# A change to a kernel

A Trainium2 kernel in Tile. Each change is traced through the code before it is run; then its result is given, and at the end why.

## The inputs

From the reference program:

~~~python
kernel_name = 'mk_macaron_d1_jaxref_r4_8deaf8'
~~~

The reference program's inputs, by name, type and shape:

~~~text
L0_attn_h: float32 [2, 2048, 256]
L0_attn_down_w: float32 [64, 256]
L0_attn_up_w: float32 [256, 64]
L0_attn_conv_w: float32 [3, 64, 4]
L0_attn_conv_b: float32 [3, 64]
L0_attn_Wr_w: float32 [3, 64, 64]
L0_attn_Wr_b: float32 [3, 64]
L0_attn_Wi_w: float32 [3, 64, 64]
L0_attn_Wi_b: float32 [3, 64]
L0_attn_log_a: float32 [3, 64]
L0_attn_out_w: float32 [3, 64, 64]
L0_attn_norm_w: float32 [3, 64]
L0_ffn_Wr: float32 [256, 8]
L0_ffn_br: float32 [8]
L0_ffn_ln_g: float32 [256]
L0_ffn_ln_b: float32 [256]
L0_ffn_W1: float32 [8, 256, 1024]
L0_ffn_b1: float32 [8, 1024]
L0_ffn_W2: float32 [8, 1024, 256]
L0_ffn_b2: float32 [8, 256]
~~~

## The kernel

This version passes the check below. Parts that the changes do not touch are left out, as marked.

~~~python
from contextlib import ExitStack
import concourse.bass as bass
import concourse.tile as tile
from concourse import mybir
from concourse._compat import with_exitstack
F32 = mybir.dt.float32
BF16 = mybir.dt.bfloat16
I32 = mybir.dt.int32
AF = mybir.ActivationFunctionType
ALU = mybir.AluOpType
AX = mybir.AxisListType
PSUM = bass.MemoryType.PSUM
DRAM = bass.MemoryType.DRAM
P = 128
B, L, D = 2, 2048, 256
T = B * L
NT = T // P
G = 4
NG = NT // G
C = D // P
EPS = 1e-5
E, F = 8, 1024
FC = F // P
TS = 256
SN = TS // P
GT = G * P // B
NJ = (T + E * (TS - 1)) // TS
NS = NJ * TS
CH = 64
NL, KC = 3, 4
W1ROW = C * F + FC
W2ROW = FC * D + D
NH = NS // P
XA = 260
X_M, X_S, X_G = 256, 258, 259
FAR = 2 * T
GONE = 2 * E * P
SHIFT = TS.bit_length() - 1
C_ID, C_TRI, C_ONE, C_BLK, C_RST, C_DESC, C_EV, C_P = 0, 128, 256, 384, 386, 426, 434, 435
C_IO, C_TI = 436, 436 + 128
C_N = C_TI + NT
P_G, P_B, P_WR, P_BR = 0, 2, 4, 20
P_CW, P_CB, P_RB, P_IB, P_LA, P_NW = 28, 40, 43, 46, 49, 52
P_N = 55
def opened_by(n):
    return min(NJ, (n + E * (TS - 1)) // TS)
def filled_by(n):
    return max(0, -(-(n - E * (TS - 1)) // TS)) if n < T else NJ
@with_exitstack
def macaron_kernel(
    ctx: ExitStack,
    tc: tile.TileContext,
    x_in: bass.AP,
    w1_rows: bass.AP,
    w2_rows: bass.AP,
    consts: bass.AP,
    params: bass.AP,
    down: bass.AP,
    up: bass.AP,
    rec: bass.AP,
    out: bass.AP,
):
    nc = tc.nc
    cpool = ctx.enter_context(tc.tile_pool(name="const", bufs=1))
    xpool = ctx.enter_context(tc.tile_pool(name="x", bufs=3))
    lpool = ctx.enter_context(tc.tile_pool(name="ln", bufs=1))
    tpool = ctx.enter_context(tc.tile_pool(name="tmp", bufs=1))
    wp = ctx.enter_context(tc.tile_pool(name="w", bufs=2))
    hp = ctx.enter_context(tc.tile_pool(name="h", bufs=2))
    psum = ctx.enter_context(tc.tile_pool(name="ps", bufs=1, space=PSUM))
    dpool = ctx.enter_context(tc.tile_pool(name="slots", bufs=1, space=DRAM))
    BANKS = {"ph": 3, "py": 1, "c0": 2, "c1": 2}
    def bank(tag, shape, name):
        return psum.tile(shape, F32, tag=tag, name=name, bufs=BANKS[tag])
    cst = cpool.tile([P, C_N], F32, tag="cst", name="cst")
    par = cpool.tile([P, P_N], F32, tag="par", name="par")
    nc.scalar.dma_start(out=cst, in_=consts)
    nc.scalar.dma_start(out=par, in_=params)
    def load_group(dst, src, g):
        for b in range(B):
            r0 = b * L + g * GT
            n0 = b * GT // P
            nc.sync.dma_start(
                out=dst[:, n0 : n0 + GT // P, 0 : src.shape[1]],
                in_=src[r0 : r0 + GT, :].rearrange("(n p) d -> p n d", p=P),
            )
    def store_group(dst, src, g):
        made = []
        for b in range(B):
            r0 = b * L + g * GT
            n0 = b * GT // P
            made.append(
                nc.sync.dma_start(
                    out=dst[r0 : r0 + GT, :].rearrange("(n p) d -> p n d", p=P),
                    in_=src[:, n0 : n0 + GT // P, :],
                )
            )
        return made
    def group_tile():
        return xpool.tile([P, G, XA], F32, tag="xg", name="xg")
    ident = cst[:, C_ID : C_ID + P]
    ones = cst[:, C_ONE : C_ONE + P]
    iota = cst[:, C_IO : C_IO + P]
    zero_one = cst[:, C_RST : C_RST + E * (1 + G)]
    power = cpool.tile([P, 2 * G], F32, tag="power", name="power")
    nc.vector.memset(power, -0.5)
    tri_b = cpool.tile([P, P], BF16, tag="tri_b", name="tri_b")
    nc.vector.tensor_copy(tri_b, cst[:, C_TRI : C_TRI + P])
    ones_b = cpool.tile([P, P], BF16, tag="ones_b", name="ones_b")
    nc.vector.memset(ones_b, 1.0)
    xa = [dpool.tile([T, XA], F32, tag=f"xa{k}", name=f"xa{k}") for k in range(2)]
    x1 = dpool.tile([T, 2 * D], F32, tag="x1", name="x1")
    XB = 3
    xes = []
    for i in range(XB):
        xe = cpool.tile([P, SN, XA], F32, tag=f"xe{i}", name=f"xe{i}")
        nc.gpsimd.memset(xe, 0.0)
        xes.append(xe)
    wr_c = cpool.tile([P, C, E], F32, tag="wr_c", name="wr_c")
    pm = bank("c0", [P, E], "pm_c")
    for c in range(C):
        nc.tensor.matmul(
# ... lines 123 to 128 left out
    class Lane:
        def __init__(self, g):
            self.lane = g % 2
        def tile(self, shape, name, dt=F32, bufs=None):
            few = 2 if len(shape) > 1 and shape[-1] * (shape[-2] if len(shape) > 2 else 1) <= 64 else 1
            return lpool.tile(shape, dt, tag=f"{name}_{self.lane}", name=name, bufs=bufs or few)
        def bank(self, shape, name):
            return bank(f"c{self.lane}", shape, name)
    def transposed(src, both, lane):
        uT = lane.tile([P, C, G * P], "uT")
        for c in range(C):
            tp = lane.bank([P, G * P], "tp")
            for n in range(G):
                nc.tensor.transpose(tp[:, n * P : (n + 1) * P], src[:, n, c * P : (c + 1) * P], ident)
            if c == 0 or not both:
                nc.scalar.copy(uT[:, c, :], tp)
            else:
                nc.vector.tensor_copy(uT[:, c, :], tp)
        return uT
    def small(shape, name, dt=F32):
        return tpool.tile(shape, dt, tag=name, name=name)
    class Route:
        def __init__(self, k, by_fill):
            self.k = k
            self.by_fill = by_fill
            self.stores = []
            self.idx, self.wrow = [], []
            self.sum = None
            self.before = self.group_state()
            for v in self.before[:4]:
                nc.gpsimd.memset(v[:, :, 0], 0.0)
            for v in self.before[4:]:
                nc.gpsimd.memset(v, 0.0)
        def group_state(self):
            st = [
                lpool.tile([P, E, 1 + G], dt, tag=name, name=name, bufs=4)
                for name, dt in (("oh", BF16), ("tiles", I32), ("fills", I32), ("at", F32))
            ]
            for name in ("number", "number_f"):
                st.append(lpool.tile([P, 1], F32, tag=name, name=name, bufs=4))
            return st
        def rank_bank(self, lane, shape, name):
            return lane.bank(shape, name) if self.k else bank("ph", shape, name)
        def add(self, g, xg):
            lane = Lane(g)
            st = lane.tile([P, G, 6], "st")
            for n in range(G):
                nc.vector.bn_stats(out=st[:, n, :], in_=xg[:, n, 0:D])
                nc.vector.bn_aggr(out=xg[:, n, X_M : X_M + 2], in_=st[:, n, :])
            ve = lane.tile([P, 2, G], "ve")
            var = xg[:, :, X_M + 1]
            nc.vector.tensor_scalar(ve[:, 0, :], var, EPS, None, ALU.add)
            nc.vector.tensor_scalar(ve[:, 1, :], var, 1.0 + EPS, EPS * EPS, ALU.mult, ALU.add)
            rs = lane.tile([P, 2, G], "rs")
            nc.gpsimd.tensor_tensor(rs, ve, power.rearrange("p (a n) -> p a n", n=G), ALU.pow)
            nc.gpsimd.tensor_copy(xg[:, :, X_S], rs[:, 1, :])
            xT = transposed(xg, False, lane)
            pl = lane.bank([E, G * P], "pl")
            for c in range(C):
                nc.tensor.matmul(pl, lhsT=wr_c[:, c, :], rhs=xT[:, c, :], start=(c == 0), stop=(c == C - 1))
            lT = lane.tile([E, G * P], "lT")
            nc.scalar.copy(lT, pl)
# ... lines 191 to 193 left out
            def tile4(name):
                return lane.tile([P, G, E], name)
            def each(v):
                return v[:, :, None].to_broadcast([P, G, E])
# ... lines 198 to 202 left out
            m = lane.tile([P, 3, G], "m")
# ... lines 204 to 224 left out
            nc.vector.tensor_tensor(mine.rearrange("p e i -> p i e"), eq, each(m[:, 2, :]), ALU.is_equal)
            def flat(v):
                return v.rearrange("p e i -> p (e i)")
            def wide(name, dt=F32):
                return lane.tile([P, E, G], name, dt)
            sums = lane.tile([P, E, 1 + G], "sums", BF16)
            nc.vector.tensor_tensor_scan(flat(sums), zero_one, flat(oh), 0.0, ALU.mult, ALU.add)
            nc.gpsimd.tensor_copy(after[0][:, :, 0], sums[:, :, G])
            rk = self.rank_bank(lane, [P, 2, E, G], "rk")
            nc.tensor.matmul(rk[:, 0], lhsT=ones_b, rhs=sums[:, :, 1 : 1 + G], start=True, stop=True)
            nc.tensor.matmul(rk[:, 1], lhsT=ones_b, rhs=sums[:, :, 0:G], start=True, stop=False)
            nc.tensor.matmul(rk[:, 1], lhsT=tri_b, rhs=mine, start=False, stop=True)
            full = wide("full", I32)
            nc.vector.tensor_scalar(full, rk[:, 0], float(TS - 1), None, ALU.add)
            now = tiles[:, :, 1 : 1 + G]
            nc.vector.tensor_scalar(now, full, SHIFT, None, ALU.arith_shift_right)
            nc.gpsimd.tensor_copy(after[1][:, :, 0], tiles[:, :, G])
            opened = lane.tile([P, G, E], "opened")
            nc.vector.tensor_tensor(opened.rearrange("p i e -> p e i"), now, tiles[:, :, 0:G], ALU.subtract)
            count = lane.tile([P, G, E], "count")
# ... lines 245 to 256 left out
            new = lane.tile([P, E, 1 + G], "new")
# ... lines 258 to 265 left out
            back, step = wide("back"), wide("step")
            nc.vector.tensor_tensor(back, new[:, :, 0:G], new[:, :, 1 : 1 + G], ALU.subtract)
            nc.vector.tensor_tensor(step, back, old, ALU.mult)
            nc.vector.tensor_tensor(step, step, new[:, :, 1 : 1 + G], ALU.add)
            nc.vector.tensor_tensor(step, step, th, ALU.subtract)
            nc.vector.scalar_tensor_tensor(step, step, float(TS), place, ALU.mult, ALU.add)
            nc.vector.tensor_tensor(step, step, mine, ALU.mult)
            slot_f = lane.tile([P, G], "slot_f")
            nc.vector.tensor_reduce(slot_f, step.rearrange("p e i -> p i e"), AX.X, ALU.add)
            slot = lane.tile([P, 3, G], "slot", I32)
            nc.vector.tensor_scalar(slot[:, 0, :], slot_f, -float(TS), None, ALU.add)
            nc.vector.tensor_scalar(slot[:, 1, :], slot[:, 0, :], P - 1, None, ALU.bitwise_and)
            nc.vector.tensor_scalar(slot[:, 2, :], slot[:, 0, :], 7, None, ALU.arith_shift_right)
            lh = lane.tile([P, 2, G], "lh")
            nc.vector.tensor_copy(lh, slot[:, 1:3, :])
            col = lane.tile([P, G, 2, NH], "col", BF16)
            hit = lane.tile([P, G, NH], "hit", BF16)
            nc.vector.tensor_tensor(
                hit,
                lh[:, 1, :, None].to_broadcast([P, G, NH]),
                iota[:, None, 0:NH].to_broadcast([P, G, NH]),
                ALU.is_equal,
            )
            nc.vector.tensor_tensor(
                col[:, :, 0, :],
                hit,
                cst[:, C_TI + g * G : C_TI + (g + 1) * G, None].to_broadcast([P, G, NH]),
                ALU.mult,
            )
            nc.vector.tensor_scalar(col[:, :, 1, :], hit, cst[:, C_P : C_P + 1], None, ALU.mult)
            pairs = lane.tile([P, 2, 1 + G, E], "pairs")
            n = G * E
            if not self.by_fill:
                nc.gpsimd.tensor_copy(pairs[:, 0, 0:G, :], at[:, :, 1 : 1 + G].rearrange("p e i -> p i e"))
            else:
# ... lines 301 to 305 left out
                filled = lane.tile([P, 1 + G, E], "filled")
# ... lines 307 to 312 left out
                turn = lane.tile([P, 1 + G, E], "turn")
# ... lines 314 to 331 left out
                )
                slots_of = pairs[:, 1, 0:G, :].rearrange("p i e -> p e i")
                nc.vector.tensor_tensor(slots_of, opened.rearrange("p i e -> p e i"), back, ALU.mult)
                nc.vector.tensor_tensor(slots_of, slots_of, new[:, :, 1 : 1 + G], ALU.add)
            kinds = 2 if self.by_fill else 1
            pt = self.rank_bank(lane, [(1 + G) * E, 2], "pt")
            for a in range(kinds):
                nc.tensor.matmul(
                    pt[0:n, a : a + 1],
# ... lines 341 to 345 left out
            of_pair = lane.tile([(1 + G) * E, 2], "of_pair")
            nc.vector.tensor_scalar(of_pair[0:n, 0:kinds], pt[0:n, 0:kinds], 1.0 / P, None, ALU.mult)
            by_turn = lane.tile([(1 + G) * E, 2, NJ], "by_turn")
            for a, v in ((0, cst[0:n, C_EV : C_EV + 1]), (1, of_pair[0:n, 1:2]))[0:kinds]:
                nc.vector.tensor_scalar(
                    by_turn[0:n, a, :], iota[0:n, 1 : 1 + NJ], of_pair[0:n, 0:1], v, ALU.is_equal, ALU.mult
                )
            got = self.rank_bank(lane, [P, 2 * NH + 2 * NJ], "got")
            for i in range(G):
                row = lane.tile([P, P], "row", BF16, 4)
                nc.vector.tensor_scalar(row, iota, lh[:, 0, i : i + 1], None, ALU.is_equal)
                nc.tensor.matmul(
                    got[:, 0 : 2 * NH],
                    lhsT=row,
                    rhs=col[:, i, :, :].rearrange("p a b -> p (a b)"),
                    start=(i == 0),
                    stop=(i == G - 1),
                )
            nc.tensor.matmul(
                got[:, 2 * NH : 2 * NH + kinds * NJ],
                lhsT=ones[0:n, :],
                rhs=by_turn[0:n, 0:kinds, :].rearrange("p a j -> p (a j)"),
                start=True,
                stop=True,
            )
            before = self.sum
            self.sum = cpool.tile([P, 2 * NH + 2 * NJ], F32, tag=f"sum{g % 2}", name="sum")
            cols = slice(0, 2 * NH + kinds * NJ)
            if g == 0:
                nc.vector.tensor_copy(self.sum[:, cols], got[:, cols])
            else:
                nc.vector.tensor_tensor(self.sum[:, cols], before[:, cols], got[:, cols], ALU.add)
            self.pi = self.sum[:, 0 : 2 * NH].rearrange("p (a c) -> p a c", a=2)
            self.turns = self.sum[:, 2 * NH :].rearrange("p (a j) -> p a j", a=2)
        def ready(self, upto, group):
            j0 = len(self.idx)
            n = upto - j0
            if n <= 0:
                return
            def part(shape, name, dt=F32):
                return cpool.tile(shape, dt, tag=f"{name}{self.k}_{j0}", name=name)
            wrow = part([P, n], "wrow", I32)
            nc.vector.tensor_scalar(
                wrow, self.turns[:, 0, j0:upto], cst[:, C_P : C_P + 1], float(GONE), ALU.add, ALU.add
            )
            idx = part([P, n, SN], "idx", I32)
            token = small([P, NJ, SN], "token")
            flat = token.rearrange("p j h -> p (j h)")
            nc.vector.tensor_scalar(flat, self.pi[:, 0, :], float(P), None, ALU.mult)
            nc.vector.tensor_tensor(flat, flat, self.pi[:, 1, :], ALU.add)
            if not self.by_fill:
                nc.vector.tensor_scalar(idx, token, float(FAR), None, ALU.add)
            else:
                mine = small([P, NJ, NJ], "mine")[:, 0:n, :]
                nc.vector.tensor_tensor(
                    mine,
                    self.turns[:, 1, j0:upto, None].to_broadcast([P, n, NJ]),
                    iota[:, None, 1 : 1 + NJ].to_broadcast([P, n, NJ]),
                    ALU.is_equal,
                )
                got = small([P, SN, NJ], "got")[:, :, 0:n]
                for h in range(SN):
                    its = small([P, NJ, NJ], f"its{h}")[:, 0:n, :]
                    nc.vector.tensor_tensor(
                        its, mine, token[:, None, :, h].to_broadcast([P, n, NJ]), ALU.mult
                    )
                    nc.vector.tensor_reduce(got[:, h, :], its, AX.X, ALU.add)
                nc.vector.tensor_scalar(idx.rearrange("p j h -> p h j"), got, float(FAR), None, ALU.add)
            for j in range(n):
                self.idx.append((idx[:, j, :], group))
                self.wrow.append(wrow[:, j : j + 1])
    def gathered(r, j):
        xe = xes[j % XB]
        idx, group = r.idx[j]
        for n in range(SN):
            got = nc.gpsimd.indirect_dma_start(
                out=xe[:, n, :],
                out_offset=None,
                in_=xa[r.k][:],
                in_offset=bass.IndirectOffsetOnAxis(ap=idx[:, n : n + 1], axis=0),
                bounds_check=T - 1,
                oob_is_err=False,
            )
            for later in r.stores[group + 1 :]:
                for store in later:
                    tc.declare_no_dep(got.ins, store.ins, reason="other rows")
        w1 = wp.tile([P, W1ROW], F32, tag="w1", name="w1")
        w2 = wp.tile([P, W2ROW], F32, tag="w2", name="w2")
        for w, rows in ((w1, w1_rows), (w2, w2_rows)):
            nc.gpsimd.indirect_dma_start(
                out=w[:],
                out_offset=None,
                in_=rows,
                in_offset=bass.IndirectOffsetOnAxis(ap=r.wrow[j], axis=0),
                bounds_check=E * P - 1,
                oob_is_err=False,
            )
        z = hp.tile([P, SN, D], F32, tag="z", name="z")
        for n in range(SN):
            nc.vector.tensor_scalar(
                z[:, n, :],
                xe[:, n, 0:D],
                xe[:, n, X_M : X_M + 1],
                xe[:, n, X_S : X_S + 1],
                ALU.subtract,
                ALU.mult,
            )
        tp = bank("ph", [P, C, TS], "tpe")
        for c in range(C):
            for n in range(SN):
                nc.tensor.transpose(tp[:, c, n * P : (n + 1) * P], z[:, n, c * P : (c + 1) * P], ident)
        xT = hp.tile([P, C, TS], F32, tag="xT", name="xT")
        for c in range(C):
            nc.vector.tensor_scalar(
                xT[:, c, :],
                tp[:, c, :],
                par[:, P_G + c : P_G + c + 1],
                par[:, P_B + c : P_B + c + 1],
                ALU.mult,
                ALU.add,
            )
        return xe, xT, w1, w2
    def expert_tile(r, j, tile_in, dst, normed, ahead):
        W = 2 * D if normed else D
        xe, xT, w1, w2 = tile_in
        hT = hp.tile([P, FC, TS], F32, tag="hT", name="hT")
        for f2 in range(FC // 2):
            ph = bank("ph", [P, 2, TS], "ph")
            for q in range(2):
                f = 2 * f2 + q
                for c in range(C):
                    nc.tensor.matmul(
                        ph[:, q, :],
                        lhsT=w1[:, c * F + f * P : c * F + (f + 1) * P],
                        rhs=xT[:, c, :],
                        start=(c == 0),
                        stop=(c == C - 1),
                    )
            for q in range(2):
                f = 2 * f2 + q
                b1 = w1[:, C * F + f : C * F + f + 1]
                if f2 % 2 == 0:
                    nc.scalar.activation(hT[:, f, :], ph[:, q, :], AF.Relu, bias=b1)
                else:
                    nc.vector.tensor_scalar(hT[:, f, :], ph[:, q, :], b1, 0.0, ALU.add, ALU.max)
        made = ahead()
        py = bank("py", [P, SN, D], "py")
        for n in range(SN):
            for f in range(FC):
                nc.tensor.matmul(
                    py[:, n, :],
                    lhsT=hT[:, f, n * P : (n + 1) * P],
                    rhs=w2[:, f * D : (f + 1) * D],
                    start=(f == 0),
                    stop=(f == FC - 1),
                )
        ye = hp.tile([P, SN, 2 * D], F32, tag="ye", name="ye")
        nc.vector.tensor_tensor(
            ye[:, :, 0:D], py, w2[:, None, FC * D : FC * D + D].to_broadcast([P, SN, D]), ALU.add
        )
        for n in range(SN):
            nc.vector.scalar_tensor_tensor(
                ye[:, n, 0:D], ye[:, n, 0:D], xe[:, n, X_G : X_G + 1], xe[:, n, 0:D], ALU.mult, ALU.add
            )
        if normed:
            st = hp.tile([P, SN, 6], F32, tag="st", name="st")
            mv = hp.tile([P, SN, 2], F32, tag="mv", name="mv")
            for n in range(SN):
                nc.vector.bn_stats(out=st[:, n, :], in_=ye[:, n, 0:D])
                nc.vector.bn_aggr(out=mv[:, n, :], in_=st[:, n, :])
            ve = hp.tile([P, SN], F32, tag="ve", name="ve")
            nc.vector.tensor_scalar(ve, mv[:, :, 1], EPS, None, ALU.add)
            rs = hp.tile([P, SN], F32, tag="rs", name="rs")
            nc.gpsimd.tensor_tensor(rs, ve, power[:, 0:SN], ALU.pow)
            for n in range(SN):
                nc.vector.tensor_scalar(
                    ye[:, n, D:W], ye[:, n, 0:D], mv[:, n, 0:1], rs[:, n : n + 1], ALU.subtract, ALU.mult
                )
        for n in range(SN):
            nc.gpsimd.indirect_dma_start(
                out=dst,
                out_offset=bass.IndirectOffsetOnAxis(ap=r.idx[j][0][:, n : n + 1], axis=0),
                in_=ye[:, n, 0:W],
                in_offset=None,
                bounds_check=T - 1,
                oob_is_err=False,
            )
        return made
    first = Route(0, False)
    for g in range(NG):
        xg = group_tile()
        load_group(xg, x_in, g)
        first.add(g, xg)
    first.ready(NJ, NG - 1)
    down_sb = cpool.tile([P, C, CH], F32, tag="down", name="down_sb")
    up_sb = cpool.tile([P, D], F32, tag="up", name="up_sb")
    rec_sb = cpool.tile([P, NL, 3, P], F32, tag="rec", name="rec_sb")
    nc.sync.dma_start(out=down_sb, in_=down)
    nc.sync.dma_start(out=up_sb, in_=up)
    nc.sync.dma_start(out=rec_sb, in_=rec)
    la = par[:, P_LA : P_LA + NL]
    def channel(name, n=NL):
        return cpool.tile([P, n], F32, tag=name, name=name)
# ... lines 549 to 551 left out
    nc.scalar.activation(w, av, AF.Exp, scale=-1.0)
# ... lines 553 to 569 left out
    PAD = KC - 1
    tails = []
    state = []
    for l in range(NL):
        tl = cpool.tile([P, PAD], F32, tag=f"tail{l}", name=f"tail{l}")
        nc.gpsimd.memset(tl, 0.0)
        tails.append(tl)
        h = cpool.tile([P, 1], F32, tag=f"state{l}", name=f"state{l}")
        nc.gpsimd.memset(h, 0.0)
        state.append(h)
    CT = GT // P
    class Chunk(Lane):
        def __init__(self, g):
            super().__init__(g)
            self.g = g
        def big(self, name):
            return self.tile([P, GT], name)
        def inputs(self, l):
            xb = self.tile([P, PAD + GT], f"xb{l}")
            nc.gpsimd.tensor_copy(xb[:, 0:PAD], tails[l])
            return xb
        def keep(self, l):
            nc.gpsimd.tensor_copy(tails[l], self.xb[:, GT : GT + PAD])
        def down(self):
            self.xb = self.inputs(0)
            self.xu = self.tile([P, G, 2 * D], "xu")
            load_group(self.xu, x1[:], self.g)
            uT = transposed(self.xu[:, :, D : 2 * D], True, self)
            pd = self.bank([P, GT], "pd")
            for b in range(B):
                half = slice(b * CH, (b + 1) * CH)
                for c in range(C):
                    nc.tensor.matmul(
                        pd[half, :],
                        lhsT=down_sb[:, c, :],
                        rhs=uT[:, c, b * GT : (b + 1) * GT],
                        start=(c == 0),
                        stop=(c == C - 1),
                    )
            nc.scalar.copy(self.xb[:, PAD : PAD + GT], pd)
            self.keep(0)
        def layer(self, l):
            def col(at):
                return par[:, at + l : at + l + 1]
            def cw(k):
                return par[:, P_CW + l * KC + k : P_CW + l * KC + k + 1]
# ... lines 616 to 656 left out
            ms = self.tile([P, CT, B], "ms")
            nc.vector.tensor_scalar(ms, pss, 1e-6, None, ALU.add)
            nc.vector.reciprocal(ms, ms)
            if l == NL - 1:
                rms = self.tile([P, CT, B], "rms")
# ... lines 662 to 686 left out
            wide = self.tile([P, CT, B, CH], "wide")
# ... lines 688 to 695 left out
            self.keep(l + 1)
    def expert_tiles(r, dst, normed):
        ready = gathered(r, 0)
        for j in range(NJ):
            ready = expert_tile(
                r, j, ready, dst, normed, lambda: gathered(r, j + 1) if j + 1 < NJ else None
            )
            yield
    second = Route(1, True)
    early = min(g for g in range(NG) if filled_by((g + 1) * G * P) > 0) + 1
    for b in range(B):
        rows = slice(b * L + early * GT, (b + 1) * L)
        nc.sync.dma_start(out=xa[1][rows, :], in_=xa[0][rows, :])
    done = 0
    tiles = expert_tiles(first, x1[:], True)
    for g in range(NG):
        upto = opened_by((g + 1) * G * P)
        for _ in range(done, upto):
            next(tiles)
        done = upto
        chunk = Chunk(g)
        chunk.down()
        for l in range(NL):
            chunk.layer(l)
        second.ready(filled_by((g + 1) * G * P), g)
    for _ in expert_tiles(second, out, False):
        pass
def _laid_out(i):
    import numpy as np
    i = {k: np.asarray(v) for k, v in i.items()}
    def a(name):
        return i["L0_" + name]
    def rows(w):
        e, k, m = w.shape
        return w.reshape(e, k // P, P, m).transpose(0, 2, 1, 3).reshape(e, P, -1)
    b1 = a("ffn_b1").reshape(E, FC, P).transpose(0, 2, 1)
    b2 = np.broadcast_to(a("ffn_b2")[:, None, :], (E, P, D))
    w1_rows = np.concatenate([rows(a("ffn_W1")), b1], axis=2).reshape(E * P, W1ROW)
    w2_rows = np.concatenate([rows(a("ffn_W2")), b2], axis=2).reshape(E * P, W2ROW)
    def chan(v):
        v = v.reshape(NL, CH, -1).transpose(1, 0, 2).reshape(CH, -1)
        return np.concatenate([v] * B, axis=0)
    params = np.concatenate(
        [
            a("ffn_ln_g").reshape(C, P).T,
            a("ffn_ln_b").reshape(C, P).T,
            a("ffn_Wr").reshape(C, P, E).transpose(1, 0, 2).reshape(P, C * E),
            np.broadcast_to(a("ffn_br")[None, :], (P, E)),
            chan(a("attn_conv_w")),
            chan(a("attn_conv_b")),
            chan(a("attn_Wr_b")),
            chan(a("attn_Wi_b")),
            chan(a("attn_log_a")),
            chan(a("attn_norm_w")),
        ],
        axis=1,
    )
    down = a("attn_down_w").T.reshape(C, P, CH).transpose(1, 0, 2)
    up = np.concatenate([a("attn_up_w").T] * B, axis=0)
    rec = np.zeros((P, NL, 3, P), np.float32)
    for k, name in enumerate(("attn_Wr_w", "attn_Wi_w", "attn_out_w")):
        for b in range(B):
            half = slice(b * CH, (b + 1) * CH)
            rec[half, :, k, half] = a(name).transpose(2, 0, 1)
    consts = np.zeros((P, C_N), np.float32)
    p = np.arange(P)
    consts[:, C_ID : C_ID + P] = np.eye(P)
    consts[:, C_TRI : C_TRI + P] = p[:, None] < p[None, :]
    consts[:, C_ONE : C_ONE + P] = 1.0
    consts[:, C_BLK : C_BLK + B] = (p[:, None] // CH == np.arange(B)[None, :]) / CH
    consts[:, C_RST : C_RST + E * (1 + G)] = np.arange(E * (1 + G)) % (1 + G) != 0
    consts[:, C_DESC : C_DESC + E] = E - np.arange(E)
    consts[:, C_EV] = p % E * P - GONE
    consts[:, C_P] = p
    consts[:, C_IO : C_IO + P] = p
    t = np.arange(NT)
    consts[:, C_TI : C_TI + NT] = t // 2 % B * (NT // B) + t // G * 2 + t % 2 - 2 * NT
    return {
        "x_in": a("attn_h").reshape(T, D),
        "w1_rows": w1_rows,
        "w2_rows": w2_rows,
        "consts": consts,
        "params": params,
        "down": down,
        "up": up,
        "rec": rec,
    }
def kernel(**inputs):
# ... lines 784 to 788 left out
    for name, v in _laid_out(inputs).items():
        v = np.ascontiguousarray(v)
        arrays[f"{name}_dram"] = v
        args.append(
            nc.dram_tensor(f"{name}_dram", v.shape, mybir.dt.from_np(v.dtype), kind="ExternalInput").ap()
        )
    args.append(nc.dram_tensor("out_dram", (T, D), F32, kind="ExternalOutput").ap())
# ... lines 796 to 800 left out
~~~

## The check

Each version is built for the chip and then run in the instruction-level simulator with its race detector on. The run must end, and the outputs must be finite and agree with the reference within bounds. A version can fail by a data race, a semaphore race, a deadlock, NaN or inf, wrong values, a read of memory that it has not written, or a refusal by the build. The simulator fills memory that was never written with NaN and refuses most reads of bytes that still belong to an earlier tile. Tile gives a tile its slot at its first write; tiles of one tag take their slots in the order in which the code first writes them, while other ready work may be reordered; a deadlock over slots is found when the kernel is built.

## Change 1, to the kernel above

~~~diff
--- before.py
+++ after.py
@@ -21,21 +21,17 @@
 EPS = 1e-5
 E, F = 8, 1024
 FC = F // P
-TS = 256
-SN = TS // P
 GT = G * P // B
-NJ = (T + E * (TS - 1)) // TS
-NS = NJ * TS
+NJ = (T + E * (P - 1)) // P
 CH = 64
 NL, KC = 3, 4
-W1ROW = C * F + FC
-W2ROW = FC * D + D
-NH = NS // P
-XA = 260
-X_M, X_S, X_G = 256, 258, 259
+W1ROW = C * F + FC + D
+W2ROW = FC * D
+XA = 259
+X_M, X_S, X_G = 256, 257, 258
 FAR = 2 * T
 GONE = 2 * E * P
-SHIFT = TS.bit_length() - 1
+SHIFT = P.bit_length() - 1
 C_ID, C_TRI, C_ONE, C_BLK, C_RST, C_DESC, C_EV, C_P = 0, 128, 256, 384, 386, 426, 434, 435
 C_IO, C_TI = 436, 436 + 128
 C_N = C_TI + NT
@@ -43,16 +39,18 @@
 P_CW, P_CB, P_RB, P_IB, P_LA, P_NW = 28, 40, 43, 46, 49, 52
 P_N = 55
 def opened_by(n):
-    return min(NJ, (n + E * (TS - 1)) // TS)
+    return min(NJ, (n + E * (P - 1)) // P)
 def filled_by(n):
-    return max(0, -(-(n - E * (TS - 1)) // TS)) if n < T else NJ
+    return max(0, -(-(n - E * (P - 1)) // P)) if n < T else NJ
+OWN = 4
+EARLY = filled_by((NG - 1) * G * P)
 @with_exitstack
 def macaron_kernel(
     ctx: ExitStack,
     tc: tile.TileContext,
     x_in: bass.AP,
     w1_rows: bass.AP,
-    w2_rows: bass.AP,
+    w2: bass.AP,
     consts: bass.AP,
     params: bass.AP,
     down: bass.AP,
@@ -110,10 +108,10 @@
     nc.vector.memset(ones_b, 1.0)
     xa = [dpool.tile([T, XA], F32, tag=f"xa{k}", name=f"xa{k}") for k in range(2)]
     x1 = dpool.tile([T, 2 * D], F32, tag="x1", name="x1")
-    XB = 3
+    XB = 4
     xes = []
     for i in range(XB):
-        xe = cpool.tile([P, SN, XA], F32, tag=f"xe{i}", name=f"xe{i}")
+        xe = cpool.tile([P, XA], F32, tag=f"xe{i}", name=f"xe{i}")
         nc.gpsimd.memset(xe, 0.0)
         xes.append(xe)
     wr_c = cpool.tile([P, C, E], F32, tag="wr_c", name="wr_c")
@@ -152,7 +150,7 @@
             self.k = k
             self.by_fill = by_fill
             self.stores = []
-            self.idx, self.wrow = [], []
+            self.idx, self.wrow, self.w2at, self.w2 = [], [], [], []
             self.sum = None
             self.before = self.group_state()
             for v in self.before[:4]:
@@ -171,17 +169,18 @@
             return lane.bank(shape, name) if self.k else bank("ph", shape, name)
         def add(self, g, xg):
             lane = Lane(g)
-            st = lane.tile([P, G, 6], "st")
+            st, mv = lane.tile([P, G, 6], "st"), lane.tile([P, G, 2], "mv")
             for n in range(G):
                 nc.vector.bn_stats(out=st[:, n, :], in_=xg[:, n, 0:D])
-                nc.vector.bn_aggr(out=xg[:, n, X_M : X_M + 2], in_=st[:, n, :])
+                nc.vector.bn_aggr(out=mv[:, n, :], in_=st[:, n, :])
             ve = lane.tile([P, 2, G], "ve")
-            var = xg[:, :, X_M + 1]
+            var = mv[:, :, 1]
             nc.vector.tensor_scalar(ve[:, 0, :], var, EPS, None, ALU.add)
             nc.vector.tensor_scalar(ve[:, 1, :], var, 1.0 + EPS, EPS * EPS, ALU.mult, ALU.add)
             rs = lane.tile([P, 2, G], "rs")
             nc.gpsimd.tensor_tensor(rs, ve, power.rearrange("p (a n) -> p a n", n=G), ALU.pow)
             nc.gpsimd.tensor_copy(xg[:, :, X_S], rs[:, 1, :])
+            nc.vector.scalar_tensor_tensor(xg[:, :, X_M], mv[:, :, 0], -1.0, rs[:, 1, :], ALU.mult, ALU.mult)
             xT = transposed(xg, False, lane)
             pl = lane.bank([E, G * P], "pl")
             for c in range(C):
@@ -235,7 +234,7 @@
             nc.tensor.matmul(rk[:, 1], lhsT=ones_b, rhs=sums[:, :, 0:G], start=True, stop=False)
             nc.tensor.matmul(rk[:, 1], lhsT=tri_b, rhs=mine, start=False, stop=True)
             full = wide("full", I32)
-            nc.vector.tensor_scalar(full, rk[:, 0], float(TS - 1), None, ALU.add)
+            nc.vector.tensor_scalar(full, rk[:, 0], float(P - 1), None, ALU.add)
             now = tiles[:, :, 1 : 1 + G]
             nc.vector.tensor_scalar(now, full, SHIFT, None, ALU.arith_shift_right)
             nc.gpsimd.tensor_copy(after[1][:, :, 0], tiles[:, :, G])
@@ -268,28 +267,28 @@
             nc.vector.tensor_tensor(step, back, old, ALU.mult)
             nc.vector.tensor_tensor(step, step, new[:, :, 1 : 1 + G], ALU.add)
             nc.vector.tensor_tensor(step, step, th, ALU.subtract)
-            nc.vector.scalar_tensor_tensor(step, step, float(TS), place, ALU.mult, ALU.add)
+            nc.vector.scalar_tensor_tensor(step, step, float(P), place, ALU.mult, ALU.add)
             nc.vector.tensor_tensor(step, step, mine, ALU.mult)
             slot_f = lane.tile([P, G], "slot_f")
             nc.vector.tensor_reduce(slot_f, step.rearrange("p e i -> p i e"), AX.X, ALU.add)
             slot = lane.tile([P, 3, G], "slot", I32)
-            nc.vector.tensor_scalar(slot[:, 0, :], slot_f, -float(TS), None, ALU.add)
+            nc.vector.tensor_scalar(slot[:, 0, :], slot_f, -float(P), None, ALU.add)
             nc.vector.tensor_scalar(slot[:, 1, :], slot[:, 0, :], P - 1, None, ALU.bitwise_and)
             nc.vector.tensor_scalar(slot[:, 2, :], slot[:, 0, :], 7, None, ALU.arith_shift_right)
             lh = lane.tile([P, 2, G], "lh")
             nc.vector.tensor_copy(lh, slot[:, 1:3, :])
-            col = lane.tile([P, G, 2, NH], "col", BF16)
-            hit = lane.tile([P, G, NH], "hit", BF16)
+            col = lane.tile([P, G, 2, NJ], "col", BF16)
+            hit = lane.tile([P, G, NJ], "hit", BF16)
             nc.vector.tensor_tensor(
                 hit,
-                lh[:, 1, :, None].to_broadcast([P, G, NH]),
-                iota[:, None, 0:NH].to_broadcast([P, G, NH]),
+                lh[:, 1, :, None].to_broadcast([P, G, NJ]),
+                iota[:, None, 0:NJ].to_broadcast([P, G, NJ]),
                 ALU.is_equal,
             )
             nc.vector.tensor_tensor(
                 col[:, :, 0, :],
                 hit,
-                cst[:, C_TI + g * G : C_TI + (g + 1) * G, None].to_broadcast([P, G, NH]),
+                cst[:, C_TI + g * G : C_TI + (g + 1) * G, None].to_broadcast([P, G, NJ]),
                 ALU.mult,
             )
             nc.vector.tensor_scalar(col[:, :, 1, :], hit, cst[:, C_P : C_P + 1], None, ALU.mult)
@@ -331,7 +330,8 @@
                     ALU.mult,
                 )
                 slots_of = pairs[:, 1, 0:G, :].rearrange("p i e -> p e i")
-                nc.vector.tensor_tensor(slots_of, opened.rearrange("p i e -> p e i"), back, ALU.mult)
+                nc.vector.tensor_tensor(slots_of, now, fills[:, :, 1 : 1 + G], ALU.subtract)
+                nc.vector.tensor_tensor(slots_of, slots_of, back, ALU.mult)
                 nc.vector.tensor_tensor(slots_of, slots_of, new[:, :, 1 : 1 + G], ALU.add)
             kinds = 2 if self.by_fill else 1
             pt = self.rank_bank(lane, [(1 + G) * E, 2], "pt")
@@ -350,33 +350,33 @@
                 nc.vector.tensor_scalar(
                     by_turn[0:n, a, :], iota[0:n, 1 : 1 + NJ], of_pair[0:n, 0:1], v, ALU.is_equal, ALU.mult
                 )
-            got = self.rank_bank(lane, [P, 2 * NH + 2 * NJ], "got")
+            got = self.rank_bank(lane, [P, 2 * NJ + 2 * NJ], "got")
             for i in range(G):
                 row = lane.tile([P, P], "row", BF16, 4)
                 nc.vector.tensor_scalar(row, iota, lh[:, 0, i : i + 1], None, ALU.is_equal)
                 nc.tensor.matmul(
-                    got[:, 0 : 2 * NH],
+                    got[:, 0 : 2 * NJ],
                     lhsT=row,
                     rhs=col[:, i, :, :].rearrange("p a b -> p (a b)"),
                     start=(i == 0),
                     stop=(i == G - 1),
                 )
             nc.tensor.matmul(
-                got[:, 2 * NH : 2 * NH + kinds * NJ],
+                got[:, 2 * NJ : 2 * NJ + kinds * NJ],
                 lhsT=ones[0:n, :],
                 rhs=by_turn[0:n, 0:kinds, :].rearrange("p a j -> p (a j)"),
                 start=True,
                 stop=True,
             )
             before = self.sum
-            self.sum = cpool.tile([P, 2 * NH + 2 * NJ], F32, tag=f"sum{g % 2}", name="sum")
-            cols = slice(0, 2 * NH + kinds * NJ)
+            self.sum = cpool.tile([P, 2 * NJ + 2 * NJ], F32, tag=f"sum{g % 2}", name="sum")
+            cols = slice(0, 2 * NJ + kinds * NJ)
             if g == 0:
                 nc.vector.tensor_copy(self.sum[:, cols], got[:, cols])
             else:
                 nc.vector.tensor_tensor(self.sum[:, cols], before[:, cols], got[:, cols], ALU.add)
-            self.pi = self.sum[:, 0 : 2 * NH].rearrange("p (a c) -> p a c", a=2)
-            self.turns = self.sum[:, 2 * NH :].rearrange("p (a j) -> p a j", a=2)
+            self.pi = self.sum[:, 0 : 2 * NJ].rearrange("p (a c) -> p a c", a=2)
+            self.turns = self.sum[:, 2 * NJ :].rearrange("p (a j) -> p a j", a=2)
         def ready(self, upto, group):
             j0 = len(self.idx)
             n = upto - j0
@@ -388,73 +388,76 @@
             nc.vector.tensor_scalar(
                 wrow, self.turns[:, 0, j0:upto], cst[:, C_P : C_P + 1], float(GONE), ALU.add, ALU.add
             )
-            idx = part([P, n, SN], "idx", I32)
-            token = small([P, NJ, SN], "token")
-            flat = token.rearrange("p j h -> p (j h)")
-            nc.vector.tensor_scalar(flat, self.pi[:, 0, :], float(P), None, ALU.mult)
-            nc.vector.tensor_tensor(flat, flat, self.pi[:, 1, :], ALU.add)
+            at = part([1, n], "at")
+            nc.vector.tensor_scalar(
+                at, self.turns[0:1, 0, j0:upto], float(GONE), float(W2ROW // P), ALU.add, ALU.mult
+            )
+            w2at = part([1, n], "w2at", I32)
+            nc.vector.tensor_scalar(w2at, at, float((E - 1) * W2ROW), None, ALU.min)
+            idx = part([P, n], "idx", I32)
+            token = small([P, NJ], "token")
+            nc.vector.scalar_tensor_tensor(
+                token, self.pi[:, 0, :], float(P), self.pi[:, 1, :], ALU.mult, ALU.add
+            )
             if not self.by_fill:
                 nc.vector.tensor_scalar(idx, token, float(FAR), None, ALU.add)
             else:
-                mine = small([P, NJ, NJ], "mine")[:, 0:n, :]
+                its = small([P, NJ - EARLY, NJ], "its")[:, 0:n, :]
                 nc.vector.tensor_tensor(
-                    mine,
+                    its,
                     self.turns[:, 1, j0:upto, None].to_broadcast([P, n, NJ]),
                     iota[:, None, 1 : 1 + NJ].to_broadcast([P, n, NJ]),
                     ALU.is_equal,
                 )
-                got = small([P, SN, NJ], "got")[:, :, 0:n]
-                for h in range(SN):
-                    its = small([P, NJ, NJ], f"its{h}")[:, 0:n, :]
-                    nc.vector.tensor_tensor(
-                        its, mine, token[:, None, :, h].to_broadcast([P, n, NJ]), ALU.mult
-                    )
-                    nc.vector.tensor_reduce(got[:, h, :], its, AX.X, ALU.add)
-                nc.vector.tensor_scalar(idx.rearrange("p j h -> p h j"), got, float(FAR), None, ALU.add)
+                nc.vector.tensor_tensor(its, its, token[:, None, :].to_broadcast([P, n, NJ]), ALU.mult)
+                got = small([P, NJ], "got")[:, 0:n]
+                nc.vector.tensor_reduce(got, its, AX.X, ALU.add)
+                nc.vector.tensor_scalar(idx, got, float(FAR), None, ALU.add)
             for j in range(n):
-                self.idx.append((idx[:, j, :], group))
+                self.idx.append((idx[:, j : j + 1], group))
                 self.wrow.append(wrow[:, j : j + 1])
+                self.w2at.append((w2at, j, n))
     def gathered(r, j):
         xe = xes[j % XB]
         idx, group = r.idx[j]
-        for n in range(SN):
-            got = nc.gpsimd.indirect_dma_start(
-                out=xe[:, n, :],
-                out_offset=None,
-                in_=xa[r.k][:],
-                in_offset=bass.IndirectOffsetOnAxis(ap=idx[:, n : n + 1], axis=0),
-                bounds_check=T - 1,
-                oob_is_err=False,
-            )
-            for later in r.stores[group + 1 :]:
-                for store in later:
-                    tc.declare_no_dep(got.ins, store.ins, reason="other rows")
+        got = nc.gpsimd.indirect_dma_start(
+            out=xe[:],
+            out_offset=None,
+            in_=xa[r.k][:],
+            in_offset=bass.IndirectOffsetOnAxis(ap=idx, axis=0),
+            bounds_check=T - 1,
+            oob_is_err=False,
+        )
+        for later in r.stores[group + 1 :]:
+            for store in later:
+                tc.declare_no_dep(got.ins, store.ins, reason="other rows")
         w1 = wp.tile([P, W1ROW], F32, tag="w1", name="w1")
-        w2 = wp.tile([P, W2ROW], F32, tag="w2", name="w2")
-        for w, rows in ((w1, w1_rows), (w2, w2_rows)):
-            nc.gpsimd.indirect_dma_start(
-                out=w[:],
-                out_offset=None,
-                in_=rows,
-                in_offset=bass.IndirectOffsetOnAxis(ap=r.wrow[j], axis=0),
-                bounds_check=E * P - 1,
-                oob_is_err=False,
-            )
-        z = hp.tile([P, SN, D], F32, tag="z", name="z")
-        for n in range(SN):
-            nc.vector.tensor_scalar(
-                z[:, n, :],
-                xe[:, n, 0:D],
-                xe[:, n, X_M : X_M + 1],
-                xe[:, n, X_S : X_S + 1],
-                ALU.subtract,
-                ALU.mult,
-            )
-        tp = bank("ph", [P, C, TS], "tpe")
+        nc.gpsimd.indirect_dma_start(
+            out=w1[:],
+            out_offset=None,
+            in_=w1_rows,
+            in_offset=bass.IndirectOffsetOnAxis(ap=r.wrow[j], axis=0),
+            bounds_check=E * P - 1,
+            oob_is_err=False,
+        )
+        if j == len(r.w2):
+            at, i, n = r.w2at[j]
+            _, more = nc.values_load_multi_w_load_instructions(
+                at[:, i : min(i + 4, n)],
+                engines=[mybir.EngineType.PE],
+                min_val=0,
+                max_val=(E - 1) * W2ROW,
+                skip_runtime_bounds_check_because="a minimum bounds it, and its terms are not negative",
+            )
+            r.w2.extend(more)
+        z = hp.tile([P, D], F32, tag="z", name="z")
+        nc.scalar.activation(
+            z, xe[:, 0:D], AF.Identity, scale=xe[:, X_S : X_S + 1], bias=xe[:, X_M : X_M + 1]
+        )
+        tp = bank("ph", [P, C, P], "tpe")
         for c in range(C):
-            for n in range(SN):
-                nc.tensor.transpose(tp[:, c, n * P : (n + 1) * P], z[:, n, c * P : (c + 1) * P], ident)
-        xT = hp.tile([P, C, TS], F32, tag="xT", name="xT")
+            nc.tensor.transpose(tp[:, c, :], z[:, c * P : (c + 1) * P], ident)
+        xT = hp.tile([P, C, P], F32, tag="xT", name="xT")
         for c in range(C):
             nc.vector.tensor_scalar(
                 xT[:, c, :],
@@ -464,15 +467,16 @@
                 ALU.mult,
                 ALU.add,
             )
-        return xe, xT, w1, w2
+        return xe, xT, w1
+    FQ = 4
     def expert_tile(r, j, tile_in, dst, normed, ahead):
         W = 2 * D if normed else D
-        xe, xT, w1, w2 = tile_in
-        hT = hp.tile([P, FC, TS], F32, tag="hT", name="hT")
-        for f2 in range(FC // 2):
-            ph = bank("ph", [P, 2, TS], "ph")
-            for q in range(2):
-                f = 2 * f2 + q
+        xe, xT, w1 = tile_in
+        hT = hp.tile([P, FC, P], F32, tag="hT", name="hT")
+        for f0 in range(0, FC, FQ):
+            ph = bank("ph", [P, FQ, P], "ph")
+            for q in range(FQ):
+                f = f0 + q
                 for c in range(C):
                     nc.tensor.matmul(
                         ph[:, q, :],
@@ -481,55 +485,48 @@
                         start=(c == 0),
                         stop=(c == C - 1),
                     )
-            for q in range(2):
-                f = 2 * f2 + q
+            for q in range(FQ):
+                f = f0 + q
                 b1 = w1[:, C * F + f : C * F + f + 1]
-                if f2 % 2 == 0:
+                if f % 2 == 0:
                     nc.scalar.activation(hT[:, f, :], ph[:, q, :], AF.Relu, bias=b1)
                 else:
                     nc.vector.tensor_scalar(hT[:, f, :], ph[:, q, :], b1, 0.0, ALU.add, ALU.max)
         made = ahead()
-        py = bank("py", [P, SN, D], "py")
-        for n in range(SN):
-            for f in range(FC):
-                nc.tensor.matmul(
-                    py[:, n, :],
-                    lhsT=hT[:, f, n * P : (n + 1) * P],
-                    rhs=w2[:, f * D : (f + 1) * D],
-                    start=(f == 0),
-                    stop=(f == FC - 1),
-                )
-        ye = hp.tile([P, SN, 2 * D], F32, tag="ye", name="ye")
-        nc.vector.tensor_tensor(
-            ye[:, :, 0:D], py, w2[:, None, FC * D : FC * D + D].to_broadcast([P, SN, D]), ALU.add
+        py = bank("py", [P, D], "py")
+        for f in range(FC):
+            nc.tensor.matmul(
+                py,
+                lhsT=hT[:, f, :],
+                rhs=w2_sb[:, bass.ds(r.w2[j] + f * D, D)],
+                start=(f == 0),
+                stop=(f == FC - 1),
+            )
+        ye = hp.tile([P, 2 * D], F32, tag="ye", name="ye")
+        nc.vector.tensor_tensor(ye[:, 0:D], py, w1[:, C * F + FC :], ALU.add)
+        nc.vector.scalar_tensor_tensor(
+            ye[:, 0:D], ye[:, 0:D], xe[:, X_G : X_G + 1], xe[:, 0:D], ALU.mult, ALU.add
         )
-        for n in range(SN):
-            nc.vector.scalar_tensor_tensor(
-                ye[:, n, 0:D], ye[:, n, 0:D], xe[:, n, X_G : X_G + 1], xe[:, n, 0:D], ALU.mult, ALU.add
-            )
         if normed:
-            st = hp.tile([P, SN, 6], F32, tag="st", name="st")
-            mv = hp.tile([P, SN, 2], F32, tag="mv", name="mv")
-            for n in range(SN):
-                nc.vector.bn_stats(out=st[:, n, :], in_=ye[:, n, 0:D])
-                nc.vector.bn_aggr(out=mv[:, n, :], in_=st[:, n, :])
-            ve = hp.tile([P, SN], F32, tag="ve", name="ve")
-            nc.vector.tensor_scalar(ve, mv[:, :, 1], EPS, None, ALU.add)
-            rs = hp.tile([P, SN], F32, tag="rs", name="rs")
-            nc.gpsimd.tensor_tensor(rs, ve, power[:, 0:SN], ALU.pow)
-            for n in range(SN):
-                nc.vector.tensor_scalar(
-                    ye[:, n, D:W], ye[:, n, 0:D], mv[:, n, 0:1], rs[:, n : n + 1], ALU.subtract, ALU.mult
-                )
-        for n in range(SN):
-            nc.gpsimd.indirect_dma_start(
-                out=dst,
-                out_offset=bass.IndirectOffsetOnAxis(ap=r.idx[j][0][:, n : n + 1], axis=0),
-                in_=ye[:, n, 0:W],
-                in_offset=None,
-                bounds_check=T - 1,
-                oob_is_err=False,
-            )
+            st = hp.tile([P, 6], F32, tag="st", name="st")
+            mv = hp.tile([P, 2], F32, tag="mv", name="mv")
+            nc.vector.bn_stats(out=st, in_=ye[:, 0:D])
+            nc.vector.bn_aggr(out=mv, in_=st)
+            ve = hp.tile([P, 1], F32, tag="ve", name="ve")
+            nc.vector.tensor_scalar(ve, mv[:, 1:2], EPS, None, ALU.add)
+            rs = hp.tile([P, 1], F32, tag="rs", name="rs")
+            nc.gpsimd.tensor_tensor(rs, ve, power[:, 0:1], ALU.pow)
+            mr = hp.tile([P, 1], F32, tag="mr", name="mr")
+            nc.vector.scalar_tensor_tensor(mr, mv[:, 0:1], -1.0, rs, ALU.mult, ALU.mult)
+            nc.scalar.activation(ye[:, D:W], ye[:, 0:D], AF.Identity, scale=rs, bias=mr)
+        nc.gpsimd.indirect_dma_start(
+            out=dst,
+            out_offset=bass.IndirectOffsetOnAxis(ap=r.idx[j][0], axis=0),
+            in_=ye[:, 0:W],
+            in_offset=None,
+            bounds_check=T - 1,
+            oob_is_err=False,
+        )
         return made
     first = Route(0, False)
     for g in range(NG):
@@ -540,6 +537,9 @@
     down_sb = cpool.tile([P, C, CH], F32, tag="down", name="down_sb")
     up_sb = cpool.tile([P, D], F32, tag="up", name="up_sb")
     rec_sb = cpool.tile([P, NL, 3, P], F32, tag="rec", name="rec_sb")
+    w2_sb = cpool.tile([P, E * W2ROW], F32, tag="w2", name="w2_sb")
+    for e in range(E):
+        nc.sync.dma_start(out=w2_sb[:, e * W2ROW : (e + 1) * W2ROW], in_=w2[:, e, :])
     nc.sync.dma_start(out=down_sb, in_=down)
     nc.sync.dma_start(out=up_sb, in_=up)
     nc.sync.dma_start(out=rec_sb, in_=rec)
@@ -702,23 +702,28 @@
             )
             yield
     second = Route(1, True)
-    early = min(g for g in range(NG) if filled_by((g + 1) * G * P) > 0) + 1
     for b in range(B):
-        rows = slice(b * L + early * GT, (b + 1) * L)
+        rows = slice(b * L + (OWN + 1) * GT, (b + 1) * L)
         nc.sync.dma_start(out=xa[1][rows, :], in_=xa[0][rows, :])
+    tiles = expert_tiles(first, x1[:], True)
+    more = None
     done = 0
-    tiles = expert_tiles(first, x1[:], True)
     for g in range(NG):
-        upto = opened_by((g + 1) * G * P)
+        upto = min(opened_by((g + 1) * G * P) + 1, NJ)
         for _ in range(done, upto):
             next(tiles)
         done = upto
         chunk = Chunk(g)
+        if g == NG - 1:
+            next(more)
         chunk.down()
         for l in range(NL):
             chunk.layer(l)
-        second.ready(filled_by((g + 1) * G * P), g)
-    for _ in expert_tiles(second, out, False):
+        if g >= OWN:
+            second.ready(filled_by((g + 1) * G * P), g)
+            if more is None:
+                more = expert_tiles(second, out, False)
+    for _ in more:
         pass
 def _laid_out(i):
     import numpy as np
@@ -730,8 +735,8 @@
         return w.reshape(e, k // P, P, m).transpose(0, 2, 1, 3).reshape(e, P, -1)
     b1 = a("ffn_b1").reshape(E, FC, P).transpose(0, 2, 1)
     b2 = np.broadcast_to(a("ffn_b2")[:, None, :], (E, P, D))
-    w1_rows = np.concatenate([rows(a("ffn_W1")), b1], axis=2).reshape(E * P, W1ROW)
-    w2_rows = np.concatenate([rows(a("ffn_W2")), b2], axis=2).reshape(E * P, W2ROW)
+    w1_rows = np.concatenate([rows(a("ffn_W1")), b1, b2], axis=2).reshape(E * P, W1ROW)
+    w2 = rows(a("ffn_W2")).transpose(1, 0, 2)
     def chan(v):
         v = v.reshape(NL, CH, -1).transpose(1, 0, 2).reshape(CH, -1)
         return np.concatenate([v] * B, axis=0)
@@ -773,7 +778,7 @@
     return {
         "x_in": a("attn_h").reshape(T, D),
         "w1_rows": w1_rows,
-        "w2_rows": w2_rows,
+        "w2": w2,
         "consts": consts,
         "params": params,
         "down": down,
~~~

### Trace

1. Hunks in order.
 - Constants: tiles drop from 256 to 128 tokens; `NJ = (4096 + 1016)//128 = 39` (was 23). `W1ROW` = 2048+8+256 = 2312, `W2ROW` = 2048, `XA` = 259, columns 256/257/258, `OWN = 4`, `EARLY`.
 - `xes`: four `[P, XA]` buffers.
 - `add`: new lane tile `mv`; `X_M` now holds -mean*rstd.
 - `add`: slots computed with P, `col`/`hit` are NJ wide, `slots_of` uses `now - fills`, `got` is 4*NJ wide.
 - `ready`: new `at`, `w2at`; `its` is `[P, NJ - EARLY, NJ]`.
 - `gathered`: one row gather, one `w1` gather, PE register loads, z on ScalarE.
 - `expert_tile`: `ph` holds 4 blocks, `w2_sb` is read at a register offset, b2 comes from `w1`.
 - `w2_sb` resident in `cpool`; prefill from group 5; one tile of `second` placed before chunk 7.
 - Host layout for `w1_rows` and `w2`.

2. Tile counts. `opened_by(512)` = 1528//128 = 11, so g=0 issues 12 tiles; g=6 gives 4600//128 = 35, so 36; g=7 is capped at 39. Each expert's last opened tile is under 128 tokens short and its others are full, so the sum of ceilings is at most floor((n+1016)/128). `filled_by`: 2560 gives ceil(1544/128) = 13; 3072 gives 17; 3584 gives 21; the last gives 39. With `if g >= OWN`, the parts have n = 13, 4, 4, 18. `EARLY` = 21 and `NJ - EARLY` = 18, so `[:, 0:n, :]` fits at every call.

3. Slots. `slot = 128*tile + place`, shifted by 7, so the value is the tile number, below 39, and `iota[:, None, 0:NJ]` covers it. `C_TI` values lie in -64..-33 and p is at most 127, both exact in BF16. An occupied slot gives token + FAR = row; an empty one gives 8192 > T-1 and is dropped by the bounds check. `token` fused as pi0*128 + pi1 equals the old two steps.

4. Does `slots_of` still name the filled tile? In a column of 128 tokens an expert opens at most one tile and fills at most one. Count 100 to 200: now 2, fills 1, difference 1, `back + new[i+1] = new[i]`: the older tile, correct. Count 100 to 128: 1-1 = 0, the current tile, correct. Count 0 to 128: opened 1 and filled 1, the same tile; the difference is 0, so the new tile, whereas `opened` would have picked the older one. The new line is needed at this size. The lines that unpack and write `fills` are left out; `group_state` allocates it as I32 beside `tiles`, with the same `[P, E, 1+G]` shape.

5. PSUM. `got` is 156*4 = 624 B, `ph` is 4*128*4 = 2048 B, `tpe` and `py` are 1 KiB: one bank each. Could `start` for q=1 damage q=0 in `ph`? The Trainium skill's PSUM page says the first-flag clears bits over the bank, not data; block q=0 has finished both c steps before q=1 starts, and matmuls run in program order, so the sums stand. One `ph` bank is now read by both ScalarE (even f) and VectorE (odd f). That same page counts read against read as a collision; Tile serialises same-bank accesses of two engines within a tensor, so the reads are ordered.

6. Normalisation. `bn_aggr` writes `mv`, then `ve`, `rs`, and `xg[:, :, X_M] = (mean * -1) * rs`. Identity with scale rs and bias -mean*rs gives (x-mean)*rs. Columns 256 and 257 are written here; `X_G`'s writer is left out but refers to the renumbered constant. The removed variance column leaves no gap in the 259-wide row. Per-partition `[P,1]` scale and bias are legal on ScalarE. In `expert_tile`, `mr` and `rs` do the same over `ye[:, D:W]`.

7. w2 offsets. An opened tile has turns = e*128 - 2048; adding GONE and multiplying by 16 gives e*2048 = e*W2ROW. An unopened tile gives 32768, cut to 14336 by `ALU.min`. The top read is 14336 + 7*256 + 256 = 16384 = E*W2ROW, the exact width of `w2_sb`. `turns` is the product with all-ones weights, so partition 0 holds the values. Host: `rows(...)` is (E,P,2048), transposed to (P,E,2048); `w2[:, e, :]` matches, and the dict position matches the parameter order.

8. Register loads. `j == len(r.w2)` fires at j=0,4,...,36 for `first`, the last load taking 3. For `second`: 0,4,8, then 12 (one value), then 13 in the next part with i=0; the list and index stay aligned. `r.w2[j]` is loaded in `gathered(j)` or an earlier one, before `expert_tile(j)`. VectorE writes `w2at` under a tracked tile before the load. Could hoisted loads hold too many registers? In code order about five to eight are live; the limit and the scheduler's handling of such loads are not given. This remains an open risk, not a finding.

9. `w1` slots. `w1` has 2 slots; tile j's is now read for b2 after `ahead()` gathers j+1. Slots for j and j+1 coexist, and j+2 is requested only in tile j+1's `ahead()`. No cycle. Unopened tiles leave `w1` rows as they were, but their scatter indices are all out of bounds and store nothing. Does the simulator object to such a stale slot? It is the same all-rows-dropped gather into a two-slot pool tile as before, but that alone proves nothing; the first two tiles of 4096 tokens are always opened, so both slots hold weights and not the NaN fill, which settles the values but not whether the bytes still belong to an earlier tile.

10. The early tile of `second`. At g=7 `more` exists since g=4. `next(more)` runs `gathered(0)` and `gathered(1)`; both indices belong to group 4 and need stores 0..4. Stores 5 and 6 are declared independent, and their rows are not named because the tiles were filled by group 4. The prefill writes rows from (OWN+1)*GT = 1280 of each batch, that is groups 5..7, so all of `xa[1]` has been written. Store 7 is traced after the gathers, so Tile gives it a write-after-read order; the gathers need nothing from chunk 7. No cycle. The remaining tiles follow the final `ready`, where `r.idx` has 39 entries.

11. `x1` reads. Chunk g loads rows whose tokens lie in tiles below `opened_by`; one more tile only adds scatters before the load. `xe[j % 4]` passes from `first` (last j=38, buffer 2) to `second` (buffer 0) under tracked reads; rows that no gather has filled are finite because of the memsets.

12. Space. `w2_sb` adds 65536 B. Pool `w` goes from 34880 to 18496. `hp`'s z, xT, hT, ye go from 32768 to 16384. `small` drops mine, its0, its1 (6348 B) for 2808 B. Net growth is about 28 KiB. Among the printed large tiles are `w2_sb` 64 KiB, `w` 18, `hp` 16, `x` 12, xu 16, uT 8, lT 4, `rec` 4.5, cst 2.3: these make roughly 145 KiB against about 208 KiB. The rest of `layer` is left out, so the total cannot be formed, but these leave some 60 KiB.

13. Weighing. No printed line yields a fault. The riskiest new access is the dynamic read `w2_sb[:, bass.ds(r.w2[j] + f * D, D)]`, closed by the `ALU.min` with `(E - 1) * W2ROW` and the eight-part load. Remaining doubts are the stale `w1` slot, register pressure and unseen space use, the last two refusals by the build. The forecast is a pass.

Verdict before the run: it passes the check (chance of passing: 77 in 100).

### Result

The version passed the check.

## Why change 1 passed

A near version read memory that it had not written, or went out of bounds:

~~~text
RuntimeError: Attempt to read data for sbuf tensor xg_117 (id: 22) accessed memory that's partially uninitialized
~~~

From that version to this one:

~~~diff
--- before.py
+++ after.py
@@ -28,5 +28,5 @@
 W1ROW = C * F + FC + D
 W2ROW = FC * D
-XA = 260
+XA = 259
 X_M, X_S, X_G = 256, 257, 258
 FAR = 2 * T
@@ -331,5 +331,6 @@
                 )
                 slots_of = pairs[:, 1, 0:G, :].rearrange("p i e -> p e i")
-                nc.vector.tensor_tensor(slots_of, opened.rearrange("p i e -> p e i"), back, ALU.mult)
+                nc.vector.tensor_tensor(slots_of, now, fills[:, :, 1 : 1 + G], ALU.subtract)
+                nc.vector.tensor_tensor(slots_of, slots_of, back, ALU.mult)
                 nc.vector.tensor_tensor(slots_of, slots_of, new[:, :, 1 : 1 + G], ALU.add)
             kinds = 2 if self.by_fill else 1
~~~

The change removes one of the row's four extra columns. Before it, `XA = 260` held data plus 256 (mean), 257 (variance, from `bn_aggr` into `X_M : X_M + 2`), 258 and 259. Now `bn_aggr` writes `mv`, and the row holds only `X_M, X_S, X_G = 256, 257, 258`. The easiest thing to break is the width: `group_tile` makes `[P, G, XA]`, and `store_group` sends `in_=src[:, n0 : n0 + GT // P, :]`, every column, written or not.

`XA = 259` keeps it right: the last column is 258, so each one has a named writer (that of `X_G` is in left-out lines).

The near version kept `XA = 260` with the same three positions. Nothing named writes column 259 of `xg`, and its run stopped on `sbuf tensor xg_117`, "partially uninitialized". The message names the tile, not the reader; the full-width store is likely, since `transposed` and `bn_stats` take columns 0 to 255 only. The deciding rule, that most reads of unwritten bytes are refused, comes from the check and the message. No printed line uses column 259 for a result, so on a chip the stray column would probably be copied without effect; not run.

The register offset is also closed: `ALU.min` caps it at 14336, and 14336 + 1792 + 256 = 16384, the width of `w2_sb`.

The trace in hindsight. Step 6 decided it: "The removed variance column leaves no gap in the 259-wide row" is exactly what the near version got wrong, though the step gave it one sentence and did not name the full-width store. It rested on the left-out writer of `X_G`.

Step 8 is false in "about five to eight are live". In code order the most is five: `gathered(4)` adds four values while only `r.w2[3]` is still to be used, and `first` has issued all 39 tiles before `next(more)`.

The pass settles, for the build and simulator, the register doubt of step 8, the stale `w1` slot of step 9 and the space total of step 12, which left-out tiles kept open. The left-out writer of `fills` in step 4 caused no failure in this run.

To carry over. When a change drops a column from a packed row and renumbers the rest, check that the row width shrinks with it, because a store of the whole row reads every column, including one that no instruction writes any more.
